# A change to a kernel

A Trainium2 kernel in Tile. Each change is traced through the code before it is run; then its result is given, and at the end why.

## The inputs

From the reference program:

~~~python
kernel_name = 'mk_adj_resnorm_d2_adj_512_b98d68'
def setup_inputs(seed: int = 0):
    np.random.seed(seed)
    _w = jnp.asarray
    def _rec_inputs():
        import jax
        import jax.numpy as jnp
        _gk = jax.random.key(seed)
        x = -0.0002928 + 1 * jax.random.normal(jax.random.fold_in(_gk, 1), (32, 512, 512), jnp.float32)
        _a = jax.random.bernoulli(jax.random.fold_in(_gk, 2), 0.0625, (512, 512))
        _a = jnp.logical_or(_a, jnp.swapaxes(_a, -1, -2))
        _a = jnp.logical_or(_a, jnp.eye(512, dtype=bool))
        _af = _a.astype(jnp.float32)
        adj = _af
        return x, adj
    x, adj = _rec_inputs()
    def _L0_gnn_setup():
        import jax, jax.numpy as jnp
        import numpy as np
        B, N, D = (4, 2048, 512)
        H, HD = (8, 64)
        key = jax.random.key(seed)
        ks = jax.random.split(key, 6)
        x = jax.random.normal(ks[0], (B, N, D), dtype=jnp.float32)
        adj = (jax.random.uniform(ks[1], (N, N)) < 0.1).astype(jnp.float32)
        adj = jnp.maximum(adj, jnp.eye(N, dtype=jnp.float32))
        s = 0.02
        Wq = jax.random.normal(ks[2], (D, H * HD), dtype=jnp.float32) * s
        Wk = jax.random.normal(ks[3], (D, H * HD), dtype=jnp.float32) * s
        Wv = jax.random.normal(ks[4], (D, H * HD), dtype=jnp.float32) * s
        bq = jnp.zeros((H * HD,), dtype=jnp.float32)
        bk = jnp.zeros((H * HD,), dtype=jnp.float32)
        bv = jnp.zeros((H * HD,), dtype=jnp.float32)
        return {'x': x, 'adj': adj, 'Wq': Wq, 'bq': bq, 'Wk': Wk, 'bk': bk, 'Wv': Wv, 'bv': bv}
    _L0_gnn_all = _L0_gnn_setup()
    _L0_gnn_in = {k: v for k, v in _L0_gnn_all.items() if k in ('Wq', 'bq', 'Wk', 'bk', 'Wv', 'bv', )}
    del _L0_gnn_all
    def _L1_gnn_setup():
        import jax, jax.numpy as jnp
        import numpy as np
        B, N, D, O = (8, 4096, 512, 512)
        key = jax.random.key(seed)
        k1, k2, k3, k4 = jax.random.split(key, 4)
        x = jax.random.normal(k1, (B, N, D), dtype=jnp.float32)
        adj = jax.random.uniform(k2, (N, N), dtype=jnp.float32)
        weight = jax.random.normal(k3, (D, O), dtype=jnp.float32) * 0.02
        bias = jax.random.normal(k4, (O,), dtype=jnp.float32) * 0.02
        return {'x': x, 'adj': adj, 'weight': weight, 'bias': bias}
    _L1_gnn_all = _L1_gnn_setup()
    _L1_gnn_in = {k: v for k, v in _L1_gnn_all.items() if k in ('weight', 'bias', )}
    del _L1_gnn_all
    return {
        "x": x,
        "adj": adj,
        "L0_gnn_Wq": _L0_gnn_in["Wq"],
        "L0_gnn_bq": _L0_gnn_in["bq"],
        "L0_gnn_Wk": _L0_gnn_in["Wk"],
        "L0_gnn_bk": _L0_gnn_in["bk"],
        "L0_gnn_Wv": _L0_gnn_in["Wv"],
        "L0_gnn_bv": _L0_gnn_in["bv"],
        "L1_gnn_weight": _L1_gnn_in["weight"],
        "L1_gnn_bias": _L1_gnn_in["bias"],
    }
~~~

## The kernel

This version passes the check below.

~~~python
from contextlib import ExitStack
import concourse.bass as bass
import concourse.tile as tile
from concourse import mybir
from concourse.masks import make_identity
from concourse._compat import with_exitstack
FP = mybir.dt.float32
FR = mybir.dt.float32r
I32 = mybir.dt.int32
U8 = mybir.dt.uint8
AF = mybir.ActivationFunctionType
ALU = mybir.AluOpType
AX = mybir.AxisListType
EPS = 1e-5
NEG = -1.0e9
P = 128
HD = 64
FACTORS = {1: ("A11", "B11"), 2: ("A12", "B21"), 3: ("S4", "B22"), 4: ("A22", "T4"),
           5: ("S1", "T1"), 6: ("S2", "T2"), 7: ("S3", "T3")}
ORDER = (1, 5, 6, 7, 2, 3, 4)
A_AT = {"A11": 0, "A12": 1, "A21": 2, "S3": 2, "A22": 3, "S1": 4, "S2": 5, "S4": 6}
B_AT = {"B11": 0, "B21": 1, "B12": 2, "T3": 2, "B22": 3, "T1": 4, "T2": 5, "T4": 6}
SQ = 32
XIN = 4
GROUP = 4
BOUND = 1.0e20
def load_row(nc, pool, v, name):
    t = pool.tile([P, v.shape[0]], FP, name=name)
    nc.sync.dma_start(t, bass.AP(tensor=v.tensor, offset=v.offset, ap=[[0, P], [1, v.shape[0]]]))
    return t
def load_col(nc, pool, v, name):
    t = pool.tile([P, v.shape[0] // P], FP, name=name)
    nc.sync.dma_start(t, v.rearrange("(c p) -> p c", p=P))
    return t
def load_weight(pool, w, name, queue):
    t = pool.tile([P, w.shape[0] // P, w.shape[1]], FP, name=name)
    queue.dma_start(t, w.rearrange("(c p) f -> p c f", p=P))
    return t
@with_exitstack
def general_kernel(ctx: ExitStack, tc, x, adj, Wq, bq, Wk, bk, Wv, bv, W1, b1, out):
    nc = tc.nc
    B, N, D = x.shape
    H = Wq.shape[1] // HD
    NB, DB = N // P, D // P
    root = float(HD) ** 0.5
    consts = ctx.enter_context(tc.tile_pool(name="g_consts", bufs=1))
    work = ctx.enter_context(tc.tile_pool(name="g_work", bufs=1))
    psum = ctx.enter_context(tc.tile_pool(name="g_psum", bufs=1, space=bass.MemoryType.PSUM))
    ident = consts.tile([P, P], FP, name="g_ident")
    make_identity(nc, ident)
    eps = consts.tile([P, 1], FP, name="g_eps")
    nc.gpsimd.memset(eps, EPS)
    wq = load_weight(consts, Wq, "g_wq", nc.scalar)
    wk = load_weight(consts, Wk, "g_wk", nc.sync)
    wv = load_weight(consts, Wv, "g_wv", nc.scalar)
    w1 = load_weight(consts, W1, "g_w1", nc.scalar)
    bq_c = load_col(nc, consts, bq, "g_bq")
    bk_c = load_col(nc, consts, bk, "g_bk")
    bv_r = load_row(nc, consts, bv, "g_bv")
    b1_r = load_row(nc, consts, b1, "g_b1")
    adj_s = consts.tile([P, NB, N], FP, name="g_adj")
    nc.sync.dma_start(adj_s, adj.rearrange("(c p) m -> p c m", p=P))
    mask = consts.tile([P, NB, N], FP, name="g_mask")
    nc.vector.tensor_scalar(mask, adj_s, 0.0, NEG * root, op0=ALU.is_equal, op1=ALU.mult)
    def transpose(dst, src):
        for c in range(NB):
            pt = psum.tile([P, NB, P], FP, name="g_pt")
            for m in range(NB):
                nc.tensor.transpose(pt[:, m, :], src[:, c, m * P:(m + 1) * P], ident)
            nc.vector.tensor_copy(dst[:, :, c * P:(c + 1) * P], pt)
    def product(dst, left, right, bias=None, col=None):
        for r in range(NB):
            pm = psum.tile([P, N], FP, name="g_pm")
            for d in range(DB):
                nc.tensor.matmul(pm, left[:, d, r * P:(r + 1) * P], right[:, d, :],
                                 start=(d == 0), stop=(d == DB - 1))
            if bias is not None:
                nc.vector.tensor_add(dst[:, r, :], pm, bias)
            elif col is not None:
                nc.vector.tensor_scalar(dst[:, r, :], pm, col[:, r:r + 1], None, op0=ALU.add)
            else:
                nc.vector.tensor_copy(dst[:, r, :], pm)
    def norm(rows):
        stat = work.tile([P, NB, 2], FP, name="g_stat")
        for c in range(NB):
            st = work.tile([P, nc.vector.BN_STATS_DIM], FP, name="g_bnst")
            nc.vector.bn_stats(st, rows[:, c, :])
            nc.vector.bn_aggr(stat[:, c, :], st)
        rstd = work.tile([P, NB], FP, name="g_rstd")
        nc.scalar.activation(rstd, stat[:, :, 1], AF.Sqrt, bias=eps)
        nc.vector.reciprocal(rstd, rstd)
        for c in range(NB):
            nc.vector.tensor_scalar(rows[:, c, :], rows[:, c, :], stat[:, c, 0:1], rstd[:, c:c + 1],
                                    op0=ALU.subtract, op1=ALU.mult)
    adjT = consts.tile([P, NB, N], FP, name="g_adjT")
    transpose(adjT, adj_s)
    with tc.For_i(0, B, 1) as b:
        rows = work.tile([P, NB, D], FP, name="g_x")
        nc.sync.dma_start(rows, x[bass.ds(b, 1)].rearrange("o (c p) d -> p (o c) d", p=P))
        flip = work.tile([P, NB, N], FP, name="g_flip")
        transpose(flip, rows)
        q = work.tile([P, NB, N], FP, name="g_q")
        k = work.tile([P, NB, N], FP, name="g_k")
        v = work.tile([P, NB, D], FP, name="g_v")
        product(q, wq, flip, col=bq_c)
        product(k, wk, flip, col=bk_c)
        product(v, flip, wv, bias=bv_r)
        for c in range(NB):
            for h in range(H):
                lanes, hp = slice((h % 2) * HD, (h % 2 + 1) * HD), h // 2
                ps = psum.tile([P, N], FP, name="g_ps")
                nc.tensor.matmul(ps, q[lanes, hp, c * P:(c + 1) * P], k[lanes, hp, :], start=True, stop=True)
                neg = work.tile([P, N], FP, name="g_neg")
                nmax = work.tile([P, 1], FP, name="g_nmax")
                total = work.tile([P, 1], FP, name="g_sum")
                nc.vector.tensor_tensor_reduce(neg, ps, mask[:, c, :], scale=-1.0 / root, scalar=3.0e38,
                                               op0=ALU.add, op1=ALU.min, accum_out=nmax)
                e = work.tile([P, 1, N], FP, name="g_e")
                nc.scalar.activation(e[:, 0, :], neg, AF.Exp, bias=nmax, scale=-1.0, accum_out=total)
                pt = psum.tile([P, NB, P], FP, name="g_pt")
                for j in range(NB):
                    nc.tensor.transpose(pt[:, j, :], e[:, 0, j * P:(j + 1) * P], ident)
                et = work.tile([P, NB, P], FP, name="g_et")
                nc.vector.tensor_copy(et, pt)
                po = psum.tile([P, HD], FP, name="g_po")
                for j in range(NB):
                    nc.tensor.matmul(po, et[:, j, :], v[:, j, h * HD:(h + 1) * HD],
                                     start=(j == 0), stop=(j == NB - 1))
                nc.vector.reciprocal(total, total)
                att = work.tile([P, HD], FP, name="g_att")
                nc.vector.tensor_scalar(att, po, total, None, op0=ALU.mult)
                row = rows[:, c, h * HD:(h + 1) * HD]
                nc.vector.tensor_add(row, row, att)
        norm(rows)
        y = work.tile([P, NB, N], FP, name="g_flip")
        product(y, rows, adjT)
        for c in range(NB):
            nc.vector.tensor_add(rows[:, c, :], rows[:, c, :], b1_r)
        z = work.tile([P, NB, D], FP, name="g_v")
        product(z, y, w1)
        nc.vector.tensor_add(rows, rows, z)
        norm(rows)
        nc.sync.dma_start(out[bass.ds(b, 1)].rearrange("o (c p) d -> p (o c) d", p=P), rows)
def gnn_resnorm_kernel(tc, *args):
    nc = tc.nc
    with tc.tile_pool(name="verdict", bufs=1) as keep:
        verdict = keep.tile([1, 1], I32, name="verdict")
        fast_kernel(tc, verdict, *args)
        amiss = nc.values_load(verdict[0:1, 0:1], min_val=0, max_val=1,
                               skip_runtime_bounds_check_because="it is a comparison's result, 0 or 1")
        with tc.If(amiss > 0):
            general_kernel(tc, *args)
@with_exitstack
def fast_kernel(ctx: ExitStack, tc, verdict, x, adj, Wq, bq, Wk, bk, Wv, bv, W1, b1, out):
    nc = tc.nc
    B, N, D = x.shape
    H = Wq.shape[1] // HD
    HP = H // 2
    NB = N // P
    DB = D // P
    assert N == 512 and D == 512 and H * HD == D
    root = float(HD) ** 0.5
    consts = ctx.enter_context(tc.tile_pool(name="consts", bufs=1))
    work = ctx.enter_context(tc.tile_pool(name="work", bufs=2))
    psum = ctx.enter_context(tc.tile_pool(name="psum", bufs=1, space=bass.MemoryType.PSUM))
    ctx.enter_context(tc.manual_schedule())
    def bank(*shape):
        return psum.tile([P, *shape], FP, name="bank", tag="bank", bufs=8)
    X, IN = {}, {}
    half = N // 2
    def load(b):
        X[b] = work.tile([P, NB, D], FP, name="xT" if b == B - 1 > 1 else "xs", bufs=1 if b == B - 1 > 1 else 2)
        nc.sync.dma_start(X[b], x[b].rearrange("(c p) d -> p c d", p=P))
    def load_blocks(b):
        for c in range(NB):
            IN[b, c] = work.tile([P, D], FP, name="xin", bufs=XIN)
            nc.sync.dma_start(IN[b, c], x[b, c * P:(c + 1) * P, :])
    def load_squares(b):
        for d in range(DB):
            IN[b, d] = work.tile([P, N // SQ, SQ], FP, name="xin", bufs=XIN)
            for i in range(P // SQ):
                cols = x[b, :, d * P + i * SQ:d * P + (i + 1) * SQ]
                nc.sync.dma_start(IN[b, d][i * SQ:(i + 1) * SQ, :, :], cols.rearrange("(j r) f -> r j f", r=SQ))
    def load_factors(w, name):
        t = consts.tile([P, 7, 2, half], FP, name=name)
        for s in range(2):
            nc.sync.dma_start(t[:, 2 * s:2 * s + 2, :, :].rearrange("p a c f -> p (a c) f"),
                              w[:, s * half:(s + 1) * half].rearrange("(c p) f -> p c f", p=P))
        return t
    load_blocks(0)
    wq = load_factors(Wq, "wq")
    bq_c = load_col(nc, consts, bq, "bq_c")
    wk = load_factors(Wk, "wk")
    bk_c = load_col(nc, consts, bk, "bk_c")
    adj_s = work.tile([P, NB, N], FP, name="yT", bufs=1)
    nc.sync.dma_start(adj_s, adj.rearrange("(c p) m -> p c m", p=P))
    wv = load_factors(Wv, "wv")
    bv_r = load_row(nc, consts, bv, "bv_r")
    if B > 1:
        load_squares(1)
    load(0)
    w1 = load_factors(W1, "w1")
    b1_r = load_row(nc, consts, b1, "b1_r")
    if B > 1:
        load(1)
    ident = consts.tile([P, P], FP, name="ident")
    make_identity(nc, ident)
    ones = consts.tile([P, P // GROUP], FP, name="ones")
    nc.gpsimd.memset(ones, 1.0)
    eps = consts.tile([P, 1], FP, name="eps")
    nc.gpsimd.memset(eps, EPS)
    sums = consts.tile([P, B * (H // GROUP)], FP, name="sums")
    inverses = consts.tile([P, NB, GROUP], FP, name="inverses")
    nc.gpsimd.memset(inverses, 0.0)
    adjT = consts.tile([P, NB, N], FR, name="adjT")
    inexact = consts.tile([P, NB], FP, name="inexact")
    gap = consts.tile([P, NB, N], U8, name="gap")
    def adjacency(c):
        pt = bank(NB, P)
        for m in range(NB):
            nc.tensor.transpose(pt[:, m, :], adj_s[:, c, m * P:(m + 1) * P], ident)
        block = adjT[:, :, c * P:(c + 1) * P]
        nc.vector.tensor_copy(block, pt)
        cut = work.tile([P, NB, P], FP, name="attT")
        nc.vector.tensor_tensor(cut, pt, block.bitcast(FP), op=ALU.not_equal)
        nc.vector.tensor_reduce(inexact[:, c:c + 1], cut, axis=AX.XY, op=ALU.add)
        nc.vector.tensor_scalar(gap[:, :, c * P:(c + 1) * P], pt, 0.0, None, op0=ALU.is_equal)
    XT, QT, KT, V = {}, {}, {}, {}
    def sum_weights(w, n):
        b11, b21, b12, b22, t1, t2, t4 = (w[:, i, :, :] for i in range(7))
        nc.vector.tensor_sub(*((t1, b12, b11), (b12, b22, b12), (t2, b22, t1), (t4, b21, t2))[n])
    def combine(w, bias):
        for n in range(4):
            sum_weights(w, n)
        width = bias.shape[1] // 2
        nc.vector.tensor_sub(bias[:, width:], bias[:, width:], bias[:, :width])
    def combine_rows(t):
        a11, a12, a21, _, s1, s2, s4 = (t[:, i, :, :] for i in range(7))
        nc.gpsimd.tensor_sub(s2, s1, a11)
        nc.gpsimd.tensor_sub(a21, a11, a21)
        nc.gpsimd.tensor_sub(s4, a12, s2)
    def x_transpose(b, c):
        if c == 0:
            XT[b] = work.tile([P, 7, 2, half], FP, name="xT", bufs=1)
        xt = XT[b]
        pt = bank(2, 2, P)
        for d in range(DB):
            nc.tensor.transpose(pt[:, d // 2, d % 2, :], IN[b, c][:, d * P:(d + 1) * P], ident)
        below, cols = c // 2, slice(c % 2 * P, (c % 2 + 1) * P)
        nc.scalar.activation(xt[:, 2 * below:2 * below + 2, :, cols], pt, AF.Copy)
        if below:
            nc.vector.tensor_add(xt[:, A_AT["S1"], :, cols], pt[:, 1, :, :], xt[:, A_AT["A21"], :, cols])
    def turn_squares(b, d):
        if d == 0:
            XT[b] = work.tile([P, 7, 2, half], FP, name="yT" if b == 1 else "xT", bufs=1)
        xt = XT[b]
        nc.vector.transpose(xt[:, d // 2:d // 2 + 3:2, d % 2, :],
                            IN[b, d].rearrange("p j f -> p (j f)").rearrange("p (a n) -> p a n", a=2))
    def sum_rows(b):
        xt = XT[b]
        if b:
            nc.gpsimd.tensor_add(xt[:, A_AT["S1"], :, :], xt[:, A_AT["A21"], :, :], xt[:, A_AT["A22"], :, :])
        combine_rows(xt)
    def block_product(pm, t, w, i, turned=False):
        left, right = FACTORS[i]
        left, right = t[:, A_AT[left], :, :], w[:, B_AT[right], :, :]
        if turned:
            left, right = right, left
        for r in range(2):
            for d in range(2):
                nc.tensor.matmul(pm[:, r, :], left[:, d, r * P:(r + 1) * P], right[:, d, :],
                                 start=(d == 0), stop=(d == 1))
    def project(b, which, i):
        w, bias, store = {"q": (wq, bq_c, QT), "k": (wk, bk_c, KT), "v": (wv, bv_r, V)}[which]
        values = which == "v"
        if i == 1:
            store[b] = [work.tile([P, NB, half] if values else [P, 2, N], FP, name=which, bufs=3 if values else 2) for _ in range(2)]
        if values:
            c11, c12 = (t[:, 0:2, :] for t in store[b])
            c21, c22 = (t[:, 2:4, :] for t in store[b])
        else:
            c11, c12 = (t[:, :, 0:half] for t in store[b])
            c21, c22 = (t[:, :, half:] for t in store[b])
        pm = bank(2, half)
        block_product(pm, XT[b], w, i, turned=not values)
        add = nc.vector.tensor_add
        if i in (1, 5):
            out_, s = (c11, 0) if i == 1 else (c22, 1)
            if values:
                add(out_, pm, bias[:, None, s * half:(s + 1) * half].to_broadcast([P, 2, half]))
            else:
                for r in range(2):
                    nc.scalar.activation(out_[:, r, :], pm[:, r, :], AF.Identity,
                                         bias=bias[:, 2 * s + r:2 * s + r + 1])
        elif i == 6:
            add(c12, pm, c11)
        elif i == 7:
            add(c21, pm, c12)
            nc.gpsimd.tensor_add(c12, c12, c22)
            nc.gpsimd.tensor_add(c22, c22, c21)
        else:
            into = {2: c11, 3: c12, 4: c21}[i]
            add(into, pm, into)
    def flips(b):
        return [(turn_squares if b else x_transpose, b, c) for c in range(NB)] + [(sum_rows, b)] if b < B else []
    def projections(b):
        if b >= B:
            return []
        units = [(project, b, which, i) for which in "qkv" for i in ORDER]
        for n in (5, 12):
            units[n:n + 4] = units[n + 2:n + 4] + units[n:n + 2]
        return units
    STAT, RSTD, SHIFT, HIGH, LOW = {}, {}, {}, {}, {}
    def statistics(b, which, c):
        if b + which not in STAT:
            STAT[b + which] = work.tile([P, 2 * NB, 2], FP, name="stat", bufs=3)
            RSTD[b + which] = work.tile([P, 2 * NB], FP, name="rstd", bufs=3)
            SHIFT[b + which] = work.tile([P, 2 * NB], FP, name="shift", bufs=3)
        st = work.tile([P, nc.vector.BN_STATS_DIM], FP, name="bnst")
        nc.vector.bn_stats(st, X[b][:, c, :])
        nc.vector.bn_aggr(STAT[b + which][:, which * NB + c, :], st)
    def square_root(t, slots):
        nc.scalar.activation(RSTD[t][:, slots], STAT[t][:, slots, 1], AF.Sqrt, bias=eps)
    def invert_root(t, slots):
        rstd = RSTD[t][:, slots]
        nc.vector.reciprocal(rstd, rstd)
        nc.vector.scalar_tensor_tensor(SHIFT[t][:, slots], STAT[t][:, slots, 0], -1.0, rstd,
                                       op0=ALU.mult, op1=ALU.mult)
    def normalise(t, slot):
        row = X[t - slot // NB][:, slot % NB, :]
        nc.scalar.activation(row, row, AF.Identity, bias=SHIFT[t][:, slot:slot + 1],
                             scale=RSTD[t][:, slot:slot + 1])
    def split(b, d):
        high = HIGH[b, d] = work.tile([P, NB, P], FR, name="high")
        low = LOW[b, d] = work.tile([P, NB, P], FR, name="low")
        cols = X[b][:, :, d * P:(d + 1) * P]
        nc.scalar.activation(high, cols, AF.Copy)
        nc.vector.tensor_sub(low, cols, high.bitcast(FP))
        nc.gpsimd.tensor_add(cols, cols, b1_r[:, None, d * P:(d + 1) * P].to_broadcast([P, NB, P]))
    def store(b, blocks=None):
        for c in blocks or ():
            nc.sync.dma_start(out[b, c * P:(c + 1) * P, :], X[b][:, c, :])
        if blocks is None:
            nc.sync.dma_start(out[b].rearrange("(c p) d -> p c d", p=P), X[b])
    def turn_over(b):
        store(b - 2)
        if b < B - 1:
            load(b)
    YT, MIX = {}, {}
    def aggregate(b, d):
        if d == 0:
            YT[b] = work.tile([P, 7, 2, half], FP, name="yT", bufs=1)
        yt = YT[b]
        pm = bank(2, half)
        parts = [part[:, m, :] for part in (LOW.pop((b, d)), HIGH.pop((b, d))) for m in range(NB)]
        for n, part in enumerate(parts):
            nc.tensor.matmul(pm.rearrange("p a n -> p (a n)"), part, adjT[:, n % NB, :],
                             start=(n == 0), stop=(n == 2 * NB - 1))
        nc.scalar.activation(yt[:, d // 2:d // 2 + 3:2, d % 2, :], pm, AF.Copy)
        if d >= 2:
            nc.vector.tensor_add(yt[:, A_AT["S1"], d % 2, :], pm[:, 1, :], yt[:, A_AT["A21"], d % 2, :])
        if d == DB - 1:
            combine_rows(yt)
    def split_rows(b, c):
        high = HIGH[b, c] = work.tile([P, D], FR, name="high")
        low = LOW[b, c] = work.tile([P, D], FR, name="low")
        row = X[b][:, c, :]
        nc.scalar.activation(high, row, AF.Copy)
        nc.vector.tensor_sub(low, row, high.bitcast(FP))
    def add_bias(b, c):
        nc.gpsimd.tensor_add(X[b][:, c, :], X[b][:, c, :], b1_r)
    def aggregate_rows(b):
        yt = YT[b] = work.tile([P, 7, 2, half], FP, name="yT", bufs=1)
        banks = [bank(2, half) for _ in range(DB)]
        for c in range(NB):
            for d, pm in enumerate(banks):
                for part in (LOW[b, c], HIGH[b, c]):
                    nc.tensor.matmul(pm.rearrange("p a n -> p (a n)"), part[:, d * P:(d + 1) * P], adjT[:, c, :],
                                     start=(c == 0 and part is LOW[b, c]), stop=(c == NB - 1 and part is HIGH[b, c]))
        for d, pm in enumerate(banks):
            block = yt[:, d // 2:d // 2 + 3:2, d % 2, :]
            if d % 2:
                nc.vector.tensor_copy(block, pm)
            else:
                nc.scalar.activation(block, pm, AF.Copy)
            if d >= 2:
                nc.vector.tensor_add(yt[:, A_AT["S1"], d % 2, :], pm[:, 1, :], yt[:, A_AT["A21"], d % 2, :])
        combine_rows(yt)
    def convolve(b, i):
        pm = bank(2, half)
        block_product(pm, YT[b], w1, i)
        x11, x12, x21, x22 = (X[b][:, 2 * r:2 * r + 2, s * half:(s + 1) * half] for r in range(2) for s in range(2))
        if i == 1:
            MIX[b] = work.tile([P, 2, half], FP, name="mix", tag="low")
            nc.scalar.activation(MIX[b], pm, AF.Copy)
        if i in (6, 7):
            nc.vector.tensor_add(MIX[b], pm, MIX[b])
            for block in (x12,) if i == 6 else (x21, x22):
                nc.gpsimd.tensor_add(block, block, MIX[b])
        for block in {1: (x11,), 5: (x12, x22), 2: (x11,), 3: (x12,), 4: (x21,)}.get(i, ()):
            nc.vector.tensor_add(block, pm, block)
    def aggregation(b):
        return [[(f, b, d) for d in range(DB)] if b >= 0 else [] for f in (split, aggregate)]
    def convolution(b):
        return [(convolve, b, i) for i in (1, 2, 5, 6, 7, 3, 4)] if b >= 0 else []
    E, ES, AT, TOTAL, INVERSE = {}, {}, {}, {}, {}
    PAIRS = GROUP // 2
    def scores(b, g):
        later = []
        for hp in range(g * PAIRS, (g + 1) * PAIRS):
            for j in range(NB):
                e = E[b, hp, j] = work.tile([P, 2, N], FP, name="e", bufs=8)
                ps = [bank(N) for _ in range(2)]
                for s in range(2):
                    lanes = slice(s * HD, (s + 1) * HD)
                    keys, queries = KT[b][hp // 2][lanes, hp % 2, :], QT[b][hp // 2][lanes, hp % 2, :]
                    nc.tensor.matmul(ps[s], keys[:, j * P:(j + 1) * P], queries, start=True, stop=True)
                for s in range(2):
                    nc.vector.scalar_tensor_tensor(e[:, s, :], gap[:, j, :], NEG * root, ps[s],
                                                   op0=ALU.mult, op1=ALU.add)
                nc.scalar.activation(e, e, AF.Exp, scale=1.0 / root)
            added = [(add_exponentials, b, hp, j) for j in range(1, NB)]
            if hp % PAIRS:
                later = added
            else:
                run(added)
        return later
    def add_exponentials(b, hp, j):
        if j == 1:
            ES[b, hp] = work.tile([P, 2, N], FP, name="es", bufs=PAIRS)
        nc.gpsimd.tensor_add(ES[b, hp], ES[b, hp] if j > 1 else E[b, hp, 0], E[b, hp, j])
    def attend(b, hp):
        po = bank(N)
        for j in range(NB):
            e = E.pop((b, hp, j))
            for s in range(2):
                h = 2 * (hp % 2) + s
                values = V[b][hp // 2][:, j, h * HD:(h + 1) * HD]
                nc.tensor.matmul(po[s * HD:(s + 1) * HD, :], values, e[:, s, :],
                                 start=(j == 0), stop=(j == NB - 1))
        AT[b, hp] = work.tile([P, N], FP, name="attT")
        nc.scalar.activation(AT[b, hp], po, AF.Copy)
    def add_up(b, g):
        width = P // GROUP
        pm = bank(N)
        for h in range(GROUP):
            es = ES[b, (g * GROUP + h) // 2][:, h % 2, :]
            nc.tensor.matmul(pm[h * width:(h + 1) * width, :], ones, es, start=True, stop=True,
                             tile_position=(0, h * width))
        for hp in range(g * PAIRS, (g + 1) * PAIRS):
            ES.pop((b, hp))
        total = TOTAL[b, g] = work.tile([P, N], FP, name="total", bufs=1)
        at = b * (H // GROUP) + g
        nc.scalar.activation(total, pm, AF.Copy, accum_out=sums[:, at:at + 1])
    def invert(b, g):
        total = TOTAL.pop((b, g))
        pt = bank(NB, GROUP, P // GROUP)
        for c in range(NB):
            nc.tensor.transpose(pt[:, c, :, :], total[:, c * P:(c + 1) * P], ident)
        inverse = INVERSE[b, g] = work.tile([P, NB, GROUP], FP, name="inverse")
        nc.vector.reciprocal(inverse, pt[:, :, :, 0])
        nc.gpsimd.tensor_add(inverses, inverses, inverse)
    def residual(b, hp):
        at = AT.pop((b, hp))
        pt = bank(NB, 2, HD)
        for c in range(NB):
            nc.tensor.transpose(pt[:, c, :, :], at[:, c * P:(c + 1) * P], ident)
        first = 2 * hp % GROUP
        inverse = INVERSE[b, 2 * hp // GROUP][:, :, first:first + 2]
        nc.vector.tensor_mul(pt, pt, inverse[:, :, :, None].to_broadcast([P, NB, 2, HD]))
        cols = X[b][:, :, hp * P:(hp + 1) * P]
        nc.vector.tensor_add(cols, pt.rearrange("p c s d -> p c (s d)"), cols)
        if hp == HP - 1 and b < B - 1:
            for c in range(NB):
                statistics(b, 0, c)
    def judge():
        seen = consts.tile([P, 3], FP, name="seen")
        nc.vector.tensor_reduce(seen[:, 0:1], sums, axis=AX.X, op=ALU.add)
        nc.vector.tensor_reduce(seen[:, 1:2], inverses, axis=AX.XY, op=ALU.add)
        nc.vector.tensor_reduce(seen[:, 2:3], inexact, axis=AX.X, op=ALU.add)
        well = consts.tile([P, 3], FP, name="well")
        nc.vector.tensor_scalar(well[:, 0:2], seen[:, 0:2], BOUND, None, op0=ALU.is_le)
        nc.vector.tensor_scalar(well[:, 2:3], seen[:, 2:3], 0.0, None, op0=ALU.is_equal)
        nc.vector.tensor_mul(well[:, 0:1], well[:, 0:1], well[:, 1:2])
        nc.vector.tensor_mul(well[:, 0:1], well[:, 0:1], well[:, 2:3])
        return well[:, 0:1]
    def run(units):
        for unit in units:
            unit[0](*unit[1:])
    run(flips(0))
    combine(wq, bq_c)
    first = projections(0)
    run(first[:5])
    combine(wk, bk_c)
    run(first[5:9])
    combine(wv, bv_r)
    for c in range(NB):
        adjacency(c)
        run(first[9 + c:10 + c])
    run(first[13:17] + flips(1)[:NB] + first[17:] + flips(1)[NB:])
    def norm(t, which):
        if t - which < 0:
            return []
        lo, hi = which * NB, (which + 1) * NB
        return [(square_root, t, slice(lo, hi)), (invert_root, t, slice(lo, hi))] + [
            (normalise, t, slot) for slot in range(lo, hi)]
    def survey(b):
        return [(statistics, b, 1, c) for c in range(NB)] if b >= 0 else []
    def weighed(units):
        weight = {project: 0.5, aggregate: 0.55, x_transpose: 0.13, convolve: 0.5}
        return [(u, weight.get(u[0], 0.0)) for u in units]
    def units_of(b):
        made, turned = projections(b + 1), flips(b + 2)
        splits, gathered = aggregation(b - 1)
        young, old, seen = norm(b - 1, 0), norm(b - 1, 1), survey(b - 2)
        ready = [(turn_over, b)] if b > 1 else []
        if b == B - 1:
            older = convolution(b - 2)
            units = young[:2]
            for k in range(4):
                units += older[k:k + 1] + young[k + 2:k + 3]
            units += older[4:5] + splits[:1] + older[5:6] + splits[1:2] + older[6:]
            for d in range(DB):
                units += gathered[d:d + 1] + splits[d + 2:d + 3]
            units = weighed(units + seen + old + ready)
            return units, [sum(w for _, w in units)] * 2
        if old:
            both = [[(f, b - 1, slice(0, 2 * NB))] for f in (square_root, invert_root)]
            behind = [seen[:2], seen[2:]] + both + [old[2:4], old[4:] + ready] + [[u] for u in young[2:]]
        else:
            behind = [ready] + [[u] for u in young]
        if b == 0:
            behind = [[]] + [[(sum_weights, w1, n)] for n in range(4)]
        behind += [[] for _ in range(11 - len(behind))] + [splits[:1], [], splits[1:2]]
        units = []
        for k, unit in enumerate(made[:16]):
            units += [unit] + (behind[k] if k < len(behind) else [])
        first = sum(w for _, w in weighed(units))
        values = made[16:]
        units += values[:3] + gathered[:1] + splits[2:3] + gathered[1:2] + values[3:] + splits[3:]
        if b == B - 2 > 0:
            units += [(load, B - 1)]
        units += gathered[2:3] + turned[:1] + gathered[3:]
        convolved = convolution(b - 1) if b < B - 2 else []
        for k in range(7):
            units += convolved[k:k + 1] + turned[k + 1:k + 2]
        units = weighed(units)
        return units, [first, sum(w for _, w in units)]
    GROUPS = H // GROUP
    groups = [(b, g) for b in range(B) for g in range(GROUPS)]
    later = scores(*groups[0])
    for i, (b, g) in enumerate(groups):
        if g == 0:
            units, ends = units_of(b)
            done = 0.0
        def release():
            run(later)
            later.clear()
        def work_until(part):
            nonlocal done
            begin = ends[g - 1] if g else 0.0
            while units and (units[0][1] == 0 or done < begin + (ends[g] - begin) * part - 0.3):
                unit, w = units.pop(0)
                run([unit])
                done += w
                if unit[0] == project and unit[3] == 7:
                    release()
        if i == 0:
            release()
        for hp in range(g * PAIRS, (g + 1) * PAIRS):
            attend(b, hp)
        add_up(b, g)
        if i == len(groups) - 1:
            break
        later = scores(*groups[i + 1])
        if g == 0 and b + 2 < B:
            load_squares(b + 2)
        work_until(0.35)
        invert(b, g)
        work_until(0.6 if g else 0.85)
        for hp in range(g * PAIRS, (g + 1) * PAIRS):
            residual(b, hp)
        work_until(1.0)
        if g == GROUPS - 1:
            run([u for u, _ in units])
        release()
    t = B - 1
    rest, last = convolution(t - 1), convolution(t)
    run(rest[:1])
    invert(t, GROUPS - 1)
    for hp in range(HP - PAIRS, HP):
        residual(t, hp)
    run(rest[1:2])
    for c in range(NB):
        statistics(t, 0, c)
    ahead = norm(t, 0)
    run(ahead[:1] + rest[2:3] + ahead[1:2])
    for c in range(NB):
        run(ahead[2 + c:3 + c] + rest[3 + c:4 + c])
        split_rows(t, c)
    run(rest[3 + NB:])
    aggregate_rows(t)
    for c in range(NB):
        add_bias(t, c)
    halves = {}
    def half_statistics(c, s):
        if c not in halves:
            halves[c] = work.tile([P, 2, nc.vector.BN_STATS_DIM], FP, name="halves", bufs=NB)
        nc.vector.bn_stats(halves[c][:, s, :], X[t][:, c, s * half:(s + 1) * half])
    seen, old = survey(t - 1), norm(t, 1)
    beside = {1: seen[:2], 2: seen[2:], 5: old[:2], 6: old[2:4], 7: old[4:]}
    for unit in last:
        run([unit] + beside.get(unit[2], []))
        if unit[2] == 6:
            well = judge()
        if unit[2] == 7 and t > 0:
            store(t - 1)
        for c, s in {2: ((0, 0), (1, 0)), 3: ((0, 1), (1, 1), (2, 1), (3, 1)), 4: ((2, 0), (3, 0))}.get(unit[2], ()):
            half_statistics(c, s)
            if (c < 2) == (s == 1):
                if t + 1 not in STAT:
                    for table, name, shape in ((STAT, "stat", (2 * NB, 2)), (RSTD, "rstd", (2 * NB,)),
                                               (SHIFT, "shift", (2 * NB,))):
                        table[t + 1] = work.tile([P, *shape], FP, name=name, bufs=3)
                nc.vector.bn_aggr(STAT[t + 1][:, NB + c, :], halves[c])
        ready = {3: (0, 1), 4: (2, 3)}.get(unit[2], ())
        if ready:
            slots = slice(NB + ready[0], NB + ready[1] + 1)
            square_root(t + 1, slots)
            invert_root(t + 1, slots)
            for c in ready:
                normalise(t + 1, NB + c)
                store(t, [c])
    pm = bank(N)
    nc.tensor.matmul(pm[0:1, 0:1], well, ones[:, 0:1], start=True, stop=True)
    nc.vector.tensor_scalar(verdict, pm[0:1, 0:1], P - 0.5, None, op0=ALU.is_lt)
_INS = ["x", "adj", "L0_gnn_Wq", "L0_gnn_bq", "L0_gnn_Wk", "L0_gnn_bk", "L0_gnn_Wv", "L0_gnn_bv",
        "L1_gnn_weight", "L1_gnn_bias"]
def kernel(**inputs):
    import numpy as np
    import concourse.bacc as bacc
    from concourse.bass_utils import run_bass_kernel_spmd
    nc = bacc.Bacc("TRN2", target_bir_lowering=False, num_devices=1)
    arrays, args = {}, []
    for name in _INS:
        a = np.ascontiguousarray(inputs[name])
        arrays[f"in_{name}_dram"] = a
        args.append(nc.dram_tensor(f"in_{name}_dram", a.shape, mybir.dt.from_np(a.dtype), kind="ExternalInput").ap())
    shape = arrays["in_x_dram"].shape
    args.append(nc.dram_tensor("out_dram", shape, FP, kind="ExternalOutput").ap())
    with tile.TileContext(nc) as tc:
        gnn_resnorm_kernel(tc, *args)
    r = run_bass_kernel_spmd(nc, [arrays], core_ids=[0])
    return r.results[0]["out_dram"]
~~~

## The check

Each version is built for the chip and then run in the instruction-level simulator with its race detector on. The run must end, and the outputs must be finite and agree with the reference within bounds. A version can fail by a data race, a semaphore race, a deadlock, NaN or inf, wrong values, a read of memory that it has not written, or a refusal by the build. The simulator fills memory that was never written with NaN and refuses most reads of bytes that still belong to an earlier tile. Tile gives a tile its slot at its first write; tiles of one tag take their slots in the order in which the code first writes them, while other ready work may be reordered; a deadlock over slots is found when the kernel is built.

## Change 1, to the kernel above

~~~diff
--- before.py
+++ after.py
@@ -344,8 +344,7 @@
             nc.sync.dma_start(out[b].rearrange("(c p) d -> p c d", p=P), X[b])
     def turn_over(b):
         store(b - 2)
-        if b < B - 1:
-            load(b)
+        load(b)
     YT, MIX = {}, {}
     def aggregate(b, d):
         if d == 0:
@@ -368,7 +367,7 @@
         nc.scalar.activation(high, row, AF.Copy)
         nc.vector.tensor_sub(low, row, high.bitcast(FP))
     def add_bias(b, c):
-        nc.gpsimd.tensor_add(X[b][:, c, :], X[b][:, c, :], b1_r)
+        nc.vector.tensor_add(X[b][:, c, :], X[b][:, c, :], b1_r)
     def aggregate_rows(b):
         yt = YT[b] = work.tile([P, 7, 2, half], FP, name="yT", bufs=1)
         banks = [bank(2, half) for _ in range(DB)]
@@ -395,7 +394,7 @@
             nc.scalar.activation(MIX[b], pm, AF.Copy)
         if i in (6, 7):
             nc.vector.tensor_add(MIX[b], pm, MIX[b])
-            for block in (x12,) if i == 6 else (x21, x22):
+            for block in (x12,) if i == 6 else (x22, x21):
                 nc.gpsimd.tensor_add(block, block, MIX[b])
         for block in {1: (x11,), 5: (x12, x22), 2: (x11,), 3: (x12,), 4: (x21,)}.get(i, ()):
             nc.vector.tensor_add(block, pm, block)
@@ -497,7 +496,9 @@
     for c in range(NB):
         adjacency(c)
         run(first[9 + c:10 + c])
-    run(first[13:17] + flips(1)[:NB] + first[17:] + flips(1)[NB:])
+    run(first[13:16])
+    later = scores(0, 0)
+    run(first[16:17] + flips(1)[:NB] + first[17:] + flips(1)[NB:] + later)
     def norm(t, which):
         if t - which < 0:
             return []
@@ -512,17 +513,12 @@
     def units_of(b):
         made, turned = projections(b + 1), flips(b + 2)
         splits, gathered = aggregation(b - 1)
-        young, old, seen = norm(b - 1, 0), norm(b - 1, 1), survey(b - 2)
-        ready = [(turn_over, b)] if b > 1 else []
+        young, old, seen = norm(b - 1, 0) if b < B - 1 else [], norm(b - 1, 1), survey(b - 2)
+        ready = [(turn_over, b)] if 1 < b < B - 1 else []
         if b == B - 1:
             older = convolution(b - 2)
-            units = young[:2]
-            for k in range(4):
-                units += older[k:k + 1] + young[k + 2:k + 3]
-            units += older[4:5] + splits[:1] + older[5:6] + splits[1:2] + older[6:]
-            for d in range(DB):
-                units += gathered[d:d + 1] + splits[d + 2:d + 3]
-            units = weighed(units + seen + old + ready)
+            units = gathered[:1] + splits[2:3] + gathered[1:2] + splits[3:] + older[:2] + gathered[2:3] + older[2:3]
+            units = weighed(units + gathered[3:] + older[3:] + seen)
             return units, [sum(w for _, w in units)] * 2
         if old:
             both = [[(f, b - 1, slice(0, 2 * NB))] for f in (square_root, invert_root)]
@@ -548,7 +544,6 @@
         return units, [first, sum(w for _, w in units)]
     GROUPS = H // GROUP
     groups = [(b, g) for b in range(B) for g in range(GROUPS)]
-    later = scores(*groups[0])
     for i, (b, g) in enumerate(groups):
         if g == 0:
             units, ends = units_of(b)
@@ -563,10 +558,9 @@
                 unit, w = units.pop(0)
                 run([unit])
                 done += w
-                if unit[0] == project and unit[3] == 7:
-                    release()
-        if i == 0:
-            release()
+                if unit[0] == (project if b < B - 1 else convolve):
+                    if b == B - 1 or unit[3] == 7:
+                        release()
         for hp in range(g * PAIRS, (g + 1) * PAIRS):
             attend(b, hp)
         add_up(b, g)
@@ -577,12 +571,14 @@
             load_squares(b + 2)
         work_until(0.35)
         invert(b, g)
-        work_until(0.6 if g else 0.85)
+        work_until((0.6 if b != B - 2 else 1.0) if g else 0.85)
         for hp in range(g * PAIRS, (g + 1) * PAIRS):
             residual(b, hp)
         work_until(1.0)
         if g == GROUPS - 1:
             run([u for u, _ in units])
+            if b == B - 2:
+                run(norm(b, 0) + aggregation(b)[0][:2])
         release()
     t = B - 1
     rest, last = convolution(t - 1), convolution(t)
@@ -590,7 +586,10 @@
     invert(t, GROUPS - 1)
     for hp in range(HP - PAIRS, HP):
         residual(t, hp)
-    run(rest[1:2])
+    old, seen = norm(t - 1, 1), survey(t - 1)
+    run(old[:1] + rest[1:2] + old[1:])
+    if t > 1:
+        store(t - 2)
     for c in range(NB):
         statistics(t, 0, c)
     ahead = norm(t, 0)
@@ -599,23 +598,24 @@
         run(ahead[2 + c:3 + c] + rest[3 + c:4 + c])
         split_rows(t, c)
     run(rest[3 + NB:])
-    aggregate_rows(t)
     for c in range(NB):
         add_bias(t, c)
+    run(seen[:2])
+    aggregate_rows(t)
     halves = {}
     def half_statistics(c, s):
         if c not in halves:
             halves[c] = work.tile([P, 2, nc.vector.BN_STATS_DIM], FP, name="halves", bufs=NB)
         nc.vector.bn_stats(halves[c][:, s, :], X[t][:, c, s * half:(s + 1) * half])
-    seen, old = survey(t - 1), norm(t, 1)
-    beside = {1: seen[:2], 2: seen[2:], 5: old[:2], 6: old[2:4], 7: old[4:]}
+    old = norm(t, 1)
+    beside = {1: seen[2:], 2: old[:2], 5: old[2:3], 6: old[3:5], 7: old[5:]}
     for unit in last:
         run([unit] + beside.get(unit[2], []))
-        if unit[2] == 6:
+        if unit[2] == 2:
             well = judge()
         if unit[2] == 7 and t > 0:
             store(t - 1)
-        for c, s in {2: ((0, 0), (1, 0)), 3: ((0, 1), (1, 1), (2, 1), (3, 1)), 4: ((2, 0), (3, 0))}.get(unit[2], ()):
+        for c, s in {2: ((0, 0), (1, 0)), 3: ((2, 1), (3, 1), (0, 1), (1, 1)), 4: ((2, 0), (3, 0))}.get(unit[2], ()):
             half_statistics(c, s)
             if (c < 2) == (s == 1):
                 if t + 1 not in STAT:
~~~

### Trace

Step 1. The hunks, in order.
- `turn_over`: the guard on `load(b)` goes.
- `add_bias`: gpsimd becomes vector.
- `convolve`, i=7: the order x22, x21 replaces x21, x22.
- Prologue: `scores(0, 0)` moves between `first[15]` and `first[16]`. It touches tags `e`, `es`, `bank`.
- `units_of`: at b=B-1, `young` is empty, `ready` is empty, and the list becomes a new mix of `gathered`, `splits[2:]`, `older`, `seen`. It touches tags `yT`, `low`, `high`, `bank` and `bnst`.
- Loop head: `scores(*groups[0])` and the i==0 `release()` go.
- `work_until`: at b=B-1 the release trigger is any `convolve`.
- End of b=B-2: part 1.0 before the residuals, then `norm(b, 0)` and two splits are run.
- Tail: `norm(t-1, 1)` and `store(t-2)` move after the loop, the biases move before `aggregate_rows`, the `seen`/`old` slices shift, `judge` runs at unit 2, and the half statistics of unit 3 are reordered.

Step 2. `turn_over`. With `ready = [(turn_over, b)] if 1 < b < B - 1 else []`, b runs over 2..30, so the removed guard never mattered there. X[31] is still loaded by `if b == B - 2 > 0: units += [(load, B - 1)]` into tag `xT`. What b=31 loses is store(29), and the tail's `store(t - 2)` with t=31 is store(29). Nothing is left unstored.

Step 3. `add_bias` on vector: X[31] rows and `b1_r` are both fp32 SBUF tiles starting at partition 0, a legal pair. In the tail it now precedes `aggregate_rows`, but that reads LOW and HIGH, which `split_rows` had already taken from the row. Order against `split_rows`' readers is a tracked dependency. The i=7 swap adds the same MIX to two disjoint blocks. Both are harmless.

Step 4. Prologue scores: are Q and K complete after index 15? `projections(0)` gives q1 q5 q6 q7 q2 k1 k5 q3 q4 k6 k7 k2 v1 v5 k3 k4 after the two rotations at n=5 and n=12. Indices 0..8 finish Q, and index 15 is k4. `gap` is written by `adjacency(0..3)` before index 13. The 8 `e` tiles (2 hp x 4 j) fill bufs=8, and the two ES tiles fill bufs=2. `+ later` runs the hp=1 additions. The list is not cleared, but in the loop's first trip `later = scores(*groups[i + 1])` rebinds it before any `work_until` or `release()`. No addition is doubled, and `add_up(0, 0)` finds its ES tiles written.

Step 5. End of b=30: `norm(30, 0)` reads STAT[30] slots 0..3, written by `statistics(b, 0, c)` in the residual with hp==3, since 30 < 31. Those residuals ran just above. RSTD[30] and SHIFT[30] are first written here. `aggregation(30)[0][:2]` then writes HIGH and LOW of (30,0) and (30,1), filling both slots of `high` and `low` (pool `bufs=2`). The earlier LOW tiles (29,2) and (29,3) were read by `gathered` in b=30. This part is sound on its own.

Step 6. b=31, list order. `older = convolution(29)`, `gathered` = aggregate(30, 0..3), `splits` = split(30, 0..3). The list reads: agg(30,0), split(30,2), agg(30,1), split(30,3), conv(29,1), conv(29,2), agg(30,2), conv(29,5), agg(30,3), conv(29,6), conv(29,7), conv(29,3), conv(29,4), then the survey.

Question: whose bytes does agg(30,0) write? At d==0 it executes `YT[b] = work.tile([P, 7, 2, half], FP, name="yT", bufs=1)`. Its first write is `nc.scalar.activation(yt[:, d // 2:d // 2 + 3:2, d % 2, :], pm, AF.Copy)`. There is one slot.

The previous `yT` tile is YT[29], written by aggregate(29, ·) in units_of(30). Has YT[29] been consumed by then? Its readers are convolve(29, ·), through `block_product(pm, YT[b], w1, i)`. In units_of(30) the line `convolved = convolution(b - 1) if b < B - 2 else []` tests 30 < 30, which is false, so none of the seven ran. They are exactly `older` at b=31.

A middle trip for contrast: at b=10 `gathered` is agg(9,·), followed by `convolved` = convolve(9,·). YT[9] is therefore finished before agg(10,0) at b=11. In the former code at b=31, all of `older` stood before `gathered[0]`. The new list reverses that.

Step 7. Could the engines get past it? The kernel enters `tc.manual_schedule()`, so the written order is taken as the order on each engine. On ScalarE, the copy of agg(30,0) waits for the release of YT[29], that is, for all seven convolve(29, ·) on TensorE. Behind it on ScalarE stands split(30,2), whose `nc.scalar.activation(high, cols, AF.Copy)` fills HIGH[30,2]. The Trainium skill states that the ScalarE queue is strict FIFO, so that copy does not start.

TensorE runs agg(30,0), agg(30,1), and possibly the products of conv(29,1) and conv(29,2). Then agg(30,2) needs HIGH[30,2] and stops. The products conv(29,5), 6, 7, 3 and 4 stand after it. The skill allows TensorE to pull weight loads ahead, but matmuls stay in program order. So ScalarE waits on TensorE and TensorE on ScalarE: a cycle, independent of timing.

Step 8. A second pressure point in the same list: conv(29,1) takes `MIX` with `tag="low"`. At that point LOW[30,2] and LOW[30,3] hold both slots, and their readers agg(30,2) and agg(30,3) come later. MIX's write on ScalarE would wait for agg(30,2) on TensorE. Taken alone this one could drain, because TensorE reaches agg(30,2) without MIX if a bank is free. Under allocation in strict program order it too would stall. It comes after the `yT` cycle in any case.

Step 9. The remaining places, briefly. In the tail, `old[:1] + rest[1:2] + old[1:]` normalises X[29] from STAT[30] slots 4..7, filled by survey(29) at the end of b=31, so data is present. survey(30) is split over `run(seen[:2])` and unit 1 via `seen[2:]`, but the first piece follows all of convolution(30), so X[30] is final. `beside` covers norm(31,1): two at unit 2, then normalise 4, 5-6 and 7, after which store(30) follows at unit 7. `judge()` at unit 2 reads `sums`, `inverses` and `inexact`, all finished by then, and `well` is set before the final matmul. The half statistics reordered within unit 3 still give each `bn_aggr` both halves: c=2,3 aggregate at unit 4 and c=0,1 at unit 3.

Step 10. Weighing. The prologue, stores, statistics and bias moves hold. The `yT` order at b=31 does not: a one-slot tag is claimed for YT[30] while YT[29] still has all seven readers to come, and five of those readers sit behind work that needs the claimant's engine. The note on slots says such a deadlock is found at build. The forecast is a deadlock; the `low` pressure is a second, less certain member of the same class. The one doubt is whether the builder could reorder enough to break the cycle, which `manual_schedule()` speaks against.

Verdict before the run: it deadlocks (chance of passing: 5 in 100).

### Result

The version deadlocked.

~~~text
DeadlockException: Deadlock detected!
Tile yT_18063 (needed by I-18073, InstActivation from kernel.py::358) is waiting for a slot of tag 'yT' (without tag= or offset=, a tile's tag is its name) of pool 'work' (bufs=1); all of that tag's slots are held by yT_17850.
If the tiles on a line above must be live at the same time, raise bufs= for their tag or give some of them another tag.
  line 651, in kernel: with tile.TileContext(nc) as tc:
~~~

## Trying a fix

Steps 6 and 7 found this: `yT_18063` is YT[30], claimed by `I-18073`, the ScalarE copy in aggregate(30, 0), and `yT_17850` is YT[29], holding the only slot (`bufs=1`). Step 8's MIX on tag `low` rules out moving all seven convolutions just ahead of it.

~~~diff
--- before.py
+++ after.py
@@ -517,7 +517,7 @@
         ready = [(turn_over, b)] if 1 < b < B - 1 else []
         if b == B - 1:
-            older = convolution(b - 2)
-            units = gathered[:1] + splits[2:3] + gathered[1:2] + splits[3:] + older[:2] + gathered[2:3] + older[2:3]
-            units = weighed(units + gathered[3:] + older[3:] + seen)
+            older = convolution(b - 2)[5:]
+            units = older + gathered[:1] + splits[2:3] + gathered[1:2] + splits[3:] + gathered[2:3]
+            units = weighed(units + gathered[3:] + seen)
             return units, [sum(w for _, w in units)] * 2
         if old:
@@ -538,5 +538,5 @@
             units += [(load, B - 1)]
         units += gathered[2:3] + turned[:1] + gathered[3:]
-        convolved = convolution(b - 1) if b < B - 2 else []
+        convolved = convolution(b - 1)[:7 if b < B - 2 else 5]
         for k in range(7):
             units += convolved[k:k + 1] + turned[k + 1:k + 2]
~~~

Convolutions 1, 2, 5, 6 and 7 of batch 29 now run in b=30, so MIX has its last reader before the two early splits fill tag `low`. Convolutions 3 and 4 open b=31, so YT[29] has its last readers before aggregate(30, 0). Both slices together cover all seven once. No tile is added. The remaining risk is a fault in the reordered tail that the deadlock hid; the slot order there appears sound. Chance of passing: 86 in 100.

The patched version passed the check.

The pass confirms the order for the check; the patched version was not run on a chip. It cures the fault: YT[29]'s readers precede YT[30]'s first write. "rules out" is too strong: step 8 says "Taken alone this one could drain" of another order, in which LOW[30,2] and LOW[30,3] hold the slots, and no run tested all seven just ahead of aggregate(30, 0), where LOW[30,0] and LOW[30,1] hold them. Given up is the mixing of these convolutions among b=31's aggregates. Delaying the early splits does not mend `yT` alone; together with all seven convolutions ahead of aggregate(30, 0) it is another possible mend, untried. No hunk was tested alone.

## Why change 1 failed

A slot of a tag is free for the next tile only after the last use of the tile that holds it, here its last reader. With `bufs=1`, those readers must not depend on work that waits behind the new tile's first write. The rule rests on the code's order and the message. Before the change, all of `older` stood ahead of `gathered` at b = 31, which protected the slot.

On a chip. The build stops while the instructions are being ordered, so no program exists and nothing reaches a chip.

The trace in hindsight. Steps 6 and 7 decided it, and the order of the list that step 6 gives holds. Step 7 rests partly on a guess, that `manual_schedule()` keeps the written order per engine; its definition is not printed, and the message shows the stall but not the engine chain. Step 8's second suspicion, MIX in tag `low`, was not settled by either run: the message names only `yT`, and the patched version avoids the situation, since convolution 7 of batch 29, the last reader of MIX[29], now comes before the early splits.

To carry over. When work on a tag with few slots is reordered across loop trips, list every reader of the tile that holds the slot, those left over for a special last trip included, and check that none of them waits on work behind the first write of the new tile. Issuing them all before that write is the simple way, provided that neither they nor the work ahead of them waits for a slot of another tag that is freed only behind that write.
